# PSUM target of the warm-up matmuls in the two attention layers

A Trainium2 kernel in raw Bass, reviewed for correctness before it was run.

## The reference

~~~python
import numpy as np
import jax
import jax.numpy as jnp
def _softmax(x, axis=-1):
    return jax.nn.softmax(x, axis=axis)
def _gelu(x):
    return jax.nn.gelu(x, approximate=True)
def _silu(x):
    return jax.nn.silu(x)
def _sigmoid(x):
    return jax.nn.sigmoid(x)
def _layernorm(x, axis=-1, eps=1e-05):
    m = jnp.mean(x, axis=axis, keepdims=True)
    v = jnp.var(x, axis=axis, keepdims=True)
    return (x - m) / jnp.sqrt(v + eps)
def _scatter_add(tgt, idx, src, axis=0):
    return tgt.at[idx].add(src)
def _segment_sum(src, seg, n):
    return jax.ops.segment_sum(src, seg, n)
kernel_name = 'mk_xattn_ffn_d2_seqx_r4_57630e'
def setup_inputs(seed: int=0):
    np.random.seed(seed)
    _w = jnp.asarray
    def _rec_inputs():
        import jax
        import jax.numpy as jnp
        _rk = jax.random.key(seed)
        x = -0.0002928 + 1 * jax.random.normal(jax.random.fold_in(_rk, 1), (4, 512, 256), jnp.float32)
        _lenS = 512 - jax.random.randint(jax.random.fold_in(_rk, 7), (4,), 0, max(1, 512 // 4) + 1, jnp.int32)
        _lenS2 = 512 - jax.random.randint(jax.random.fold_in(_rk, 8), (4,), 0, max(1, 512 // 4) + 1, jnp.int32)
        _ctx_1024P = jax.random.normal(jax.random.fold_in(_rk, 11), (4, 16, 256), jnp.float32)
        _ctx_1024c = jax.random.dirichlet(jax.random.fold_in(_rk, 511), 0.3 * jnp.ones((16,), jnp.float32), (4, 512))
        _ctx_1024t = jnp.einsum('bsk,bkd->bsd', _ctx_1024c, _ctx_1024P)
        _ctx_1024t = _ctx_1024t * jax.lax.rsqrt(jnp.mean(jnp.square(_ctx_1024t)) + 1e-12) * 0.953939
        ctx_1024 = -1.39393e-06 + 0.999914 * (_ctx_1024t + 0.3 * jax.random.normal(jax.random.fold_in(_rk, 611), (4, 512, 256), jnp.float32))
        return (x, ctx_1024)
    x, ctx_1024 = _rec_inputs()
    def _L0_xattn_setup():
        import jax, jax.numpy as jnp
        import numpy as np
        ROPE_BASE = 10000.0
        def rotate_half(x):
            d = x.shape[-1] // 2
            return jnp.concatenate([-x[..., d:], x[..., :d]], axis=-1)
        def rope_cos_sin(seq_len, head_dim, dtype=jnp.float32):
            inv_freq = 1.0 / ROPE_BASE ** (jnp.arange(0, head_dim, 2, dtype=jnp.float32) / head_dim)
            t = jnp.arange(seq_len, dtype=jnp.float32)
            freqs = jnp.outer(t, inv_freq)
            emb = jnp.concatenate([freqs, freqs], axis=-1)
            return (jnp.cos(emb).astype(dtype), jnp.sin(emb).astype(dtype))
        def alibi_slopes(num_heads):
            return jnp.asarray([2.0 ** (-8.0 * i / num_heads) for i in range(1, num_heads + 1)], dtype=jnp.float32)
        key = jax.random.key(seed)
        k1, k2, k3 = jax.random.split(key, 3)
        B, T, H = (2, 512, 256)
        return {'q': jax.random.normal(k1, (B, T, H), dtype=jnp.float32), 'k': jax.random.normal(k2, (B, T, H), dtype=jnp.float32), 'v': jax.random.normal(k3, (B, T, H), dtype=jnp.float32), 'num_heads': 16}
    _L0_xattn_all = _L0_xattn_setup()
    _L0_xattn_in = {k: v for k, v in _L0_xattn_all.items() if k in ()}
    del _L0_xattn_all
    def _L0_ffn_setup():
        import jax, jax.numpy as jnp
        import numpy as np
        B, T, D, F, E = (2, 256, 256, 1024, 8)
        EPS = 1e-06
        key = jax.random.key(seed)
        k = jax.random.split(key, 5)
        scale = 0.02
        return {'x': jax.random.normal(k[0], (B, T, D), dtype=jnp.float32), 'rms_w': jnp.ones((D,), dtype=jnp.float32), 'gate_w': jax.random.normal(k[1], (E, D), dtype=jnp.float32) * scale, 'W1': jax.random.normal(k[2], (E, D, F), dtype=jnp.float32) * scale, 'b1': jnp.zeros((E, F), dtype=jnp.float32), 'W2': jax.random.normal(k[3], (E, F, D), dtype=jnp.float32) * scale, 'b2': jnp.zeros((E, D), dtype=jnp.float32)}
    _L0_ffn_all = _L0_ffn_setup()
    _L0_ffn_in = {k: v for k, v in _L0_ffn_all.items() if k in ('rms_w', 'gate_w', 'W1', 'b1', 'W2', 'b2')}
    del _L0_ffn_all
    def _L1_xattn_setup():
        import jax, jax.numpy as jnp
        import numpy as np
        HIDDEN = 256
        HEADS = 16
        D_K = HIDDEN // HEADS
        B, S = (2, 512)
        key = jax.random.key(seed)
        ks = jax.random.split(key, 11)
        sc = 1.0 / np.sqrt(HIDDEN)
        inp = {'q': jax.random.normal(ks[0], (B, S, HIDDEN), jnp.float32), 'k': jax.random.normal(ks[1], (B, S, HIDDEN), jnp.float32), 'v': jax.random.normal(ks[2], (B, S, HIDDEN), jnp.float32), 'Wq': jax.random.normal(ks[3], (HIDDEN, HIDDEN), jnp.float32) * sc, 'bq': jnp.zeros((HIDDEN,), jnp.float32), 'Wk': jax.random.normal(ks[4], (HIDDEN, HIDDEN), jnp.float32) * sc, 'bk': jnp.zeros((HIDDEN,), jnp.float32), 'Wv': jax.random.normal(ks[5], (HIDDEN, HIDDEN), jnp.float32) * sc, 'bv': jnp.zeros((HIDDEN,), jnp.float32), 'Wo': jax.random.normal(ks[6], (HIDDEN, HIDDEN), jnp.float32) * sc, 'bo': jnp.zeros((HIDDEN,), jnp.float32)}
        return inp
    _L1_xattn_all = _L1_xattn_setup()
    _L1_xattn_in = {k: v for k, v in _L1_xattn_all.items() if k in ('Wq', 'bq', 'Wk', 'bk', 'Wv', 'bv', 'Wo', 'bo')}
    del _L1_xattn_all
    def _L1_ffn_setup():
        import jax, jax.numpy as jnp
        import numpy as np
        N, T, D = (4, 1024, 256)
        NUM_EXPERTS = 8
        EXPERT_CAP = 2.0
        MLP_RATIO = 4
        HIDDEN = MLP_RATIO * D
        key = jax.random.key(seed)
        k1, k2, k3, k4 = jax.random.split(key, 4)
        x = jax.random.normal(k1, (N, T, D), dtype=jnp.float32)
        gate_w = jax.random.truncated_normal(k2, -2.0, 2.0, (D, NUM_EXPERTS), dtype=jnp.float32) * 0.02
        w1 = jax.random.normal(k3, (NUM_EXPERTS, D, HIDDEN), dtype=jnp.float32) * 0.02
        w2 = jax.random.normal(k4, (NUM_EXPERTS, HIDDEN, D), dtype=jnp.float32) * 0.02
        return {'x': x, 'gate_w': gate_w, 'w1': w1, 'w2': w2}
    _L1_ffn_all = _L1_ffn_setup()
    _L1_ffn_in = {k: v for k, v in _L1_ffn_all.items() if k in ('gate_w', 'w1', 'w2')}
    del _L1_ffn_all
    return {'x': x, 'ctx_1024': ctx_1024, 'L0_ffn_rms_w': _L0_ffn_in['rms_w'], 'L0_ffn_gate_w': _L0_ffn_in['gate_w'], 'L0_ffn_W1': _L0_ffn_in['W1'], 'L0_ffn_b1': _L0_ffn_in['b1'], 'L0_ffn_W2': _L0_ffn_in['W2'], 'L0_ffn_b2': _L0_ffn_in['b2'], 'L1_xattn_Wq': _L1_xattn_in['Wq'], 'L1_xattn_bq': _L1_xattn_in['bq'], 'L1_xattn_Wk': _L1_xattn_in['Wk'], 'L1_xattn_bk': _L1_xattn_in['bk'], 'L1_xattn_Wv': _L1_xattn_in['Wv'], 'L1_xattn_bv': _L1_xattn_in['bv'], 'L1_xattn_Wo': _L1_xattn_in['Wo'], 'L1_xattn_bo': _L1_xattn_in['bo'], 'L1_ffn_gate_w': _L1_ffn_in['gate_w'], 'L1_ffn_w1': _L1_ffn_in['w1'], 'L1_ffn_w2': _L1_ffn_in['w2']}
def reference(x, ctx_1024, L0_ffn_rms_w, L0_ffn_gate_w, L0_ffn_W1, L0_ffn_b1, L0_ffn_W2, L0_ffn_b2, L1_xattn_Wq, L1_xattn_bq, L1_xattn_Wk, L1_xattn_bk, L1_xattn_Wv, L1_xattn_bv, L1_xattn_Wo, L1_xattn_bo, L1_ffn_gate_w, L1_ffn_w1, L1_ffn_w2):
    import jax
    import jax.numpy as jnp
    def _L0_xattn_ref(q, k, v, num_heads):
        import jax, jax.numpy as jnp
        import numpy as np
        ROPE_BASE = 10000.0
        def rotate_half(x):
            d = x.shape[-1] // 2
            return jnp.concatenate([-x[..., d:], x[..., :d]], axis=-1)
        def rope_cos_sin(seq_len, head_dim, dtype=jnp.float32):
            inv_freq = 1.0 / ROPE_BASE ** (jnp.arange(0, head_dim, 2, dtype=jnp.float32) / head_dim)
            t = jnp.arange(seq_len, dtype=jnp.float32)
            freqs = jnp.outer(t, inv_freq)
            emb = jnp.concatenate([freqs, freqs], axis=-1)
            return (jnp.cos(emb).astype(dtype), jnp.sin(emb).astype(dtype))
        def alibi_slopes(num_heads):
            return jnp.asarray([2.0 ** (-8.0 * i / num_heads) for i in range(1, num_heads + 1)], dtype=jnp.float32)
        B, T, H = q.shape
        nh = num_heads
        hd = H // nh
        q = q.reshape(B, T, nh, hd)
        k = k.reshape(B, T, nh, hd)
        v = v.reshape(B, T, nh, hd)
        cos, sin = rope_cos_sin(T, hd, q.dtype)
        cos = cos[None, :, None, :]
        sin = sin[None, :, None, :]
        q = q * cos + rotate_half(q) * sin
        k = k * cos + rotate_half(k) * sin
        rel = jnp.arange(T)[None, :] - jnp.arange(T)[:, None]
        bias = alibi_slopes(nh)[:, None, None] * rel.astype(q.dtype)
        scale = 1.0 / jnp.sqrt(jnp.asarray(hd, dtype=q.dtype))
        scores = jnp.einsum('bqhd,bkhd->bhqk', q, k) * scale + bias[None]
        attn = jax.nn.softmax(scores, axis=-1)
        out = jnp.einsum('bhqk,bkhd->bqhd', attn, v)
        return out.reshape(B, T, H)
    def _L0_ffn_ref(x, rms_w, gate_w, W1, b1, W2, b2):
        import jax, jax.numpy as jnp
        import numpy as np
        B, T, D, F, E = (2, 256, 256, 1024, 8)
        EPS = 1e-06
        ms = jnp.mean(x * x, axis=-1, keepdims=True)
        xn = x * jax.lax.rsqrt(ms + EPS) * rms_w
        logits = jnp.einsum('btd,ed->bte', xn, gate_w)
        scores = jax.nn.softmax(logits, axis=-1)
        top1_idx = jnp.argmax(scores, axis=-1)
        top1_score = jnp.max(scores, axis=-1)
        out = jnp.zeros_like(xn)
        for e in range(E):
            h = jax.nn.silu(jnp.einsum('btd,df->btf', xn, W1[e]) + b1[e])
            ye = jnp.einsum('btf,fd->btd', h, W2[e]) + b2[e]
            out = jnp.where((top1_idx == e)[..., None], ye, out)
        return out * top1_score[..., None]
    def _L1_xattn_ref(q, k, v, Wq, bq, Wk, bk, Wv, bv, Wo, bo):
        import jax, jax.numpy as jnp
        import numpy as np
        HIDDEN = 256
        HEADS = 16
        D_K = HIDDEN // HEADS
        B, S = (2, 512)
        bs = q.shape[0]
        def proj(x, W, b):
            y = x @ W.T + b
            return y.reshape(bs, -1, HEADS, D_K).transpose(0, 2, 1, 3)
        qh, kh, vh = (proj(q, Wq, bq), proj(k, Wk, bk), proj(v, Wv, bv))
        scores = jnp.einsum('bhqd,bhkd->bhqk', qh, kh) / jnp.sqrt(jnp.float32(D_K))
        attn = jax.nn.softmax(scores, axis=-1)
        x = jnp.einsum('bhqk,bhkd->bhqd', attn, vh)
        x = x.transpose(0, 2, 1, 3).reshape(bs, -1, HEADS * D_K)
        return x @ Wo.T + bo
    def _L1_ffn_ref(x, gate_w, w1, w2):
        import jax, jax.numpy as jnp
        import numpy as np
        N, T, D = (4, 1024, 256)
        NUM_EXPERTS = 8
        EXPERT_CAP = 2.0
        MLP_RATIO = 4
        HIDDEN = MLP_RATIO * D
        x = x.astype(jnp.float32)
        n, t, d = x.shape
        k = int(EXPERT_CAP * t / NUM_EXPERTS)
        scores = jnp.einsum('ntd,de->nte', x, gate_w)
        probs = jax.nn.softmax(scores, axis=-1)
        probs = jnp.transpose(probs, (0, 2, 1))
        g, m = jax.lax.top_k(probs, k)
        xin = jax.vmap(lambda xb, mb: xb[mb])(x, m)
        h = jax.nn.gelu(jnp.einsum('nekd,edf->nekf', xin, w1))
        h = jnp.einsum('nekf,efd->nekd', h, w2)
        weighted = g[..., None] * h
        flat_idx = (m + jnp.arange(n, dtype=m.dtype)[:, None, None] * t).reshape(-1)
        out = jnp.zeros((n * t, d), dtype=jnp.float32).at[flat_idx].add(weighted.reshape(-1, d))
        out = out.reshape(n, t, d)
        return out.astype(jnp.bfloat16)
    x = x + _L0_xattn_ref(_layernorm(x, axis=-1), ctx_1024, ctx_1024, 16)
    x = x + _L0_ffn_ref(_layernorm(x, axis=-1), L0_ffn_rms_w, L0_ffn_gate_w, L0_ffn_W1, L0_ffn_b1, L0_ffn_W2, L0_ffn_b2)
    x = x + _L1_xattn_ref(_layernorm(x, axis=-1), ctx_1024, ctx_1024, L1_xattn_Wq, L1_xattn_bq, L1_xattn_Wk, L1_xattn_bk, L1_xattn_Wv, L1_xattn_bv, L1_xattn_Wo, L1_xattn_bo)
    x = x + _L1_ffn_ref(_layernorm(x, axis=-1), L1_ffn_gate_w, L1_ffn_w1, L1_ffn_w2)
    return x
_drawn_inputs = setup_inputs
def setup_inputs(seed=0):
    import zlib
    import numpy as np
    out = dict(_drawn_inputs(seed))
    spreads = {'L0_ffn_rms_w': (1.0, 0.6),
     'L0_ffn_b1': (0.0, 0.8),
     'L0_ffn_b2': (0.0, 0.509),
     'L1_xattn_bq': (0.0, 0.514),
     'L1_xattn_bk': (0.0, 0.8),
     'L1_xattn_bv': (0.0, 0.1),
     'L1_xattn_bo': (0.0, 0.1)}
    factors = {'L0_ffn_W1': 3.303,
     'L0_ffn_W2': 3.098,
     'L1_ffn_gate_w': 3.48,
     'L1_ffn_w1': 3.086,
     'L1_ffn_w2': 3.009}
    for name, (base, spread) in spreads.items():
        noise = np.random.default_rng([zlib.crc32(name.encode()), seed]).standard_normal(out[name].shape)
        drawn = base * np.exp(spread * noise) if base else spread * noise
        out[name] = jnp.asarray(drawn.astype(out[name].dtype))
    for name, factor in factors.items():
        out[name] = (out[name] * factor).astype(out[name].dtype)
    return out
~~~

## The kernel before

This version failed with a data race:

~~~text
PsumBankConflict: PSUM bank conflict (core 0): Activation READ(ps_misc) and the earlier PE WRITE(ps_misc) both use PSUM bank 7, partitions 0-31, and nothing orders them: the earlier instruction is PE instruction #17 and engine Activation is only synchronized with PE instructions through #8. Two engines may not access one 2048-byte PSUM bank within the same 32-partition quadrant at the same time, reads included and whether or not their bytes overlap (here partitions 0-127 on PE and 0-127 on Activation): the bank is one single-ported RAM per partition and the hardware does not arbitrate. On trn2 the NEFF runs to completion and NRT reports TRAINIUM_NC_ERROR_TYPE_PSUM_COLLISION (NRT_EXEC_COMPLETED_WITH_ERR, code 1004), a colliding read can return corrupted data and a colliding Activation or DVE write is mostly dropped; measured for every pairing of a PE write, an Activation read or write and a DVE read or write in one block, clean across quadrants and across banks. Order the two with a semaphore wait, or put them on different banks. (neuron-cc's scheduler fences such pairs, in a pass concourse does not run; Tile serializes the accesses to each PSUM bank.)
Prior Instruction I-439 :  PE Matmult out=[dt.float32@ps_misc_set:[[512, 128], [1, 128]]] in=[dt.float32@ident_set:[[128, 128], [1, 128]], dt.float32@ident_set:[[128, 128], [1, 128]]] start_tensor_calc=True stop_tensor_calc=True tile_size=(128, 128) tile_position=(0, 0) 
[cut]
~~~

Parts that the change does not touch are left out, as marked.

~~~python
from contextlib import ExitStack
import concourse.bass as bass
from concourse import mybir
ALU = mybir.AluOpType
ACT = mybir.ActivationFunctionType
AX = mybir.AxisListType
F32 = mybir.dt.float32
F32R = mybir.dt.float32r
BF16 = mybir.dt.bfloat16
I32 = mybir.dt.int32
U32 = mybir.dt.uint32
P = 128
B, T, D = 4, 512, 256
H, HD = 16, 16
E, F = 8, 1024
NT = B * T // P
TB = T // P
DC = D // P
FC = F // P
HG = 4
NG = H // HG
SLOTS = B * NG
STEPS = SLOTS * TB
VW = 32
PAIR = 2
HALF_P = P // 2
QK_ROWS = 3 * HD
BIAS_ROWS = 4
MAX_ROWS = 2 * PAIR
AHEAD = 8
SEL_TILES = B * T // P + E - 1
CAP = 2 * T // E
LN_EPS = 1e-5
RMS_EPS = 1e-6
RSQRT_MAGIC = float(0x5F3759DF)
# ... lines 36 to 112 left out
def attention(nc, m, layer, dram):
# ... lines 114 to 117 left out
    M_ROWS = QK_ROWS + n_bias
    S_ROWS = M_ROWS + MAX_ROWS
    NV = 2 if layer == 0 else B
    with ExitStack() as ctx:
        def sb(name, shape, dt):
            return ctx.enter_context(nc.sbuf_tensor(f"a{layer}_{name}", shape, dt))
        def sem(name):
            return m.ctx.enter_context(nc.semaphore(f"a{layer}_{name}"))
# ... lines 126 to 194 left out
        x = m.x
        misc = m.ps_misc
        ring = m.ps_ring
        n_const = 2
# ... lines 199 to 207 left out
        def bank(job):
            return ring[:, index[job]] if layer == 1 and job in first else misc
        def groups(b, part):
            if b == 0:
# ... lines 212 to 256 left out
        with nc.Block() as block:
            @block.sync
            def _(sp):
# ... lines 260 to 287 left out
                                sp.wait_ge(k_first, 48)
                            sp.wait_ge(q_first, 96)
                        else:
                            if layer == 0:
                                sp.wait_ge(k_stored, 48 * b)
                            for j in range(2):
                                sp.wait_ge(q_stored[j], 48 * b)
                        if b >= 2:
                            sp.wait_ge(st_full, 8 * NG * (b - 1))
                    elif b >= 2:
                        sp.wait_ge(mx_full, 8 * (NG * (b - 1) + groups(b, part)[0]) + 1)
                    if layer == 1 and b >= 2:
                        load_keys(b, part)
                    for par in range(2):
                        rows_in_place(qa, q_scr, b, part, par).then_inc(landed(b, part), 16)
                        if layer == 0:
                            rows_in_place(ka, k_scr, b, part, par).then_inc(landed(b, part), 16)
                def load_max(s):
                    b, g = s // NG, s % NG
                    sp.wait_ge(misc_free, index["m", s] + 1)
                    if b >= 2:
                        sp.wait_ge(st_full, 8 * (s - 2 * NG + 1))
                    for par in range(2):
                        rows = slice(par * HALF_P + M_ROWS, par * HALF_P + S_ROWS)
                        sp.dma_start(qa[rows, b % 2, g].bitcast(F32),
                                     max_t[MAX_ROWS * par:MAX_ROWS * (par + 1), s % 2].bitcast(F32).unsqueeze(1).to_broadcast([MAX_ROWS, PAIR, T])).then_inc(max_in[s % 2], 16)
                if layer == 0:
                    load_x(0)
                    sp.dma_start(m.ident[:], dram["ident"]).then_inc(m.ident_in, 16)
                    sp.dma_start(ctx_t[:, 0], dram["ctx_t"][0].rearrange("p (c t) -> p c t", c=DC)).then_inc(ctx_in[0], 16)
                    sp.dma_start(cos_t[:], dram["cos_t"]).then_inc(consts_in, 16)
                    sp.dma_start(sin_t[:], dram["sin_t"]).then_inc(consts_in, 16)
                    sp.dma_start(ctx_v[:, 0], dram["ctx"][0].rearrange("p (j d) -> p j d", j=TB)).then_inc(ctx_in[0], 16)
                    for b in range(1, B):
                        load_x(b)
                    load_ctx(1)
                else:
                    load_y(0)
                    load_y(1)
                    load_keys(0, 0)
                    load_keys(0, 1)
                    load_y(2)
                    load_y(3)
                    load_keys(0, 2)
                if layer == 0:
                    sp.wait_ge(k_ready, 1)
                    store_keys(sp, 0)
                sp.wait_ge(q_ready, 2)
                for i in range(2):
                    store_queries(sp, i)
                for part in range(3):
                    load(0, part)
                if layer == 1:
                    for part in range(2):
                        load_keys(1, part)
                for t in steps:
                    for b in range(1, B):
                        if layer == 0 and b >= 2 and t == 16 * b - 38:
                            load_ctx(b)
                    for job in ended.get((t, 1), []):
                        if job[0] == "m":
                            load_max(job[1])
                    for b in range(1, B):
                        for part in range(2):
                            if t == 16 * b - 15 + 4 * part:
                                load(b, part)
            @block.gpsimd
            def _(pool):
                chain = Counter(pool, pool_chain)
                pool.memset(vaug[:, :, :, :, HD:HD + 1], 1.0)
                pool.memset(vaug[:, :, :, :, HD + 1:VW], 0.0).then_inc(vaug_set, 1)
                def constant_rows(piece):
                    f, g0, g1 = ((0, 0, 1), (0, 1, NG), (1, 0, NG))[piece]
                    kinds = ((ka, QK_ROWS, "k_bias"), (qa, QK_ROWS, "q_bias"))[:2 if layer == 0 else 0] + ((ka, M_ROWS, "k_select"),)
                    for dst, at, name in kinds:
                        for par in range(2):
                            src = dram[name] if name == "k_select" else dram[name][par]
                            pool.dma_start(dst[par * HALF_P + at:par * HALF_P + at + 4, f, g0:g1].rearrange("r g p t -> r (g p t)"),
                                           src[:, g0:g1].rearrange("r g p t -> r (g p t)")).then_inc(rows_in[piece % 2], 16)
                constant_rows(0)
                def queries(i):
                    split_queries(pool, chain, i)
                    if i >= 2:
                        pool.wait_ge(q_ready, i + 1)
                        store_queries(pool, i)
                def keys(b):
                    rotated_keys(pool, chain, b)
                    if b:
                        pool.wait_ge(k_ready, b + 1)
                        store_keys(pool, b)
                def values(b):
                    if b >= 2:
                        pool.wait_ge(pv_done, 16 * (b - 1))
                    pool.wait_ge(vaug_set, 1)
                    pool.wait_ge(ctx_in[b % 2], 16 * n_ctx * (b // 2 + 1))
                    pool.tensor_copy(vaug[:, b % 2, :, :, 0:HD], ctx_v[:, b % 2].rearrange("p j (h d) -> p j h d", d=HD)).then_inc(v_ready, 1)
                if layer == 0:
                    pool.wait_ge(consts_in, 16 * n_const)
                    queries(0)
                    constant_rows(1)
                    values(0)
                    pool.wait_ge(stats_done, 2)
                else:
                    constant_rows(1)
                for t in steps:
                    if t == -4:
                        constant_rows(2)
                    if layer == 0:
                        for b in range(1, B):
                            if t == max(16 * b - 33, -AHEAD):
                                keys(b)
                            if t == 16 * b - 13:
                                values(b)
                    for pos in range(2):
                        for job in ended.get((t, pos), []):
                            if job[0] == "q":
                                queries(job[1])
                            if job[0] == "o" and layer == 0:
                                s = job[1]
                                b, g = s // NG, s % NG
                                pool.wait_ge(misc_free, index[job] + 1)
                                xs = x[:, TB * b:TB * (b + 1), g * HG * HD:(g + 1) * HG * HD]
                                pool.tensor_tensor(xs, xs, att[:, s % 2], ALU.add).then_inc(att_added, 1)
                    if layer == 1:
                        for b in range(B):
                            if t == max(16 * b - 12, -2):
                                pool.wait_ge(xn_ready, 4 * (b + 1))
                                pool.wait_ge(bo_ready, 1)
                                xs = x[:, TB * b:TB * (b + 1)]
                                pool.tensor_tensor(xs, xs, bo[:].unsqueeze(1).to_broadcast([P, TB, D]), ALU.add).then_inc(att_added, 1)
            @block.tensor
            def _(pe):
                def job_m(job, n):
                    s = job[1]
                    pe.wait_ge(neg_ready, s + 1)
                    for qt in range(TB):
                        ins = pe.transpose(misc[0:2 * MAX_ROWS, qt * P:(qt + 1) * P],
                                           neg_max[:, s % 2, qt].rearrange("p a c h -> p (a c h)").bitcast(F32), m.ident[:])
                    return ins
                def job_o(job, n):
                    s = job[1]
                    pe.wait_ge(out_copied, s + 1)
                    for qt in range(TB):
                        ins = pe.transpose(misc[:, qt * P:(qt + 1) * P], out_sb[:, s % 2, qt * P:(qt + 1) * P], m.ident[:])
                    return ins
                def job_xt(job, n):
                    i = job[1]
                    to = bank(job)
                    pe.wait_ge(xn_ready, 2 * (i + 1))
                    for c in range(DC):
                        for j in range(2):
                            ins = pe.transpose(to[:, (2 * c + j) * P:(2 * c + j + 1) * P], xn[:, i % 2, j, c * P:(c + 1) * P], m.ident[:])
                    return ins
                def job_q1(job, o):
                    i = job[1]
                    if o == 0:
                        pe.wait_ge(misc_free, index["qt", i] + 1)
                    for c in range(DC):
                        ins = pe.matmul(bank(job)[:, 2 * o * P:2 * (o + 1) * P], wq[:, c, o * P:(o + 1) * P], xnt[:, i % 2, c], start=(c == 0), stop=(c == DC - 1))
                    return ins
                def values(n):
                    b, half = n // 2, n % 2
                    if n >= 2:
                        pe.wait_ge(v_ready, n - 1)
                    for jj in range(2):
                        j = 2 * half + jj
                        for c in range(DC):
                            ins = pe.matmul(ring[:, 4 + n % 2, jj * D:(jj + 1) * D], ctx_t[:, b, c, j * P:(j + 1) * P], wv[:, c], start=(c == 0), stop=(c == DC - 1))
                    ins.then_inc(v_full, 1)
                def bias_out():
                    for c in range(DC):
                        ins = pe.matmul(m.ps_out[:, 0:D], m.bv_t[:, c:c + 1].to_broadcast([P, P]), wo[:, c], start=(c == 0), stop=(c == DC - 1))
                    ins.then_inc(bo_full, 1)
                def keep_awake(n):
                    for _ in range(n):
                        pe.matmul(misc[:, 0:P], m.ident[:], m.ident[:], start=True, stop=True)
                def job_at(job, n):
                    _, b, c = job
                    pe.wait_ge(misc_free, index["o", NG * b + NG - 1] + 1)
                    for qt in range(TB):
                        ins = pe.transpose(misc[:, qt * P:(qt + 1) * P], att[:, qt, c * P:(c + 1) * P], m.ident[:])
                    return ins
                def job_a(job, jj):
                    _, b, half = job
                    qt = 2 * half + jj
                    pe.wait_ge(misc_free, index["at", b, 1] + 1)
                    for c in range(DC):
                        ins = pe.matmul(misc[:, jj * D:(jj + 1) * D], att_t[:, c, qt * P:(qt + 1) * P], wo[:, c], start=(c == 0), stop=(c == DC - 1))
                    return ins
                run = {"m": job_m, "o": job_o, "at": job_at, "a": job_a,
                       "q": job_xt if layer == 0 else job_q1, "qt": job_xt}
                last_piece = {"a": 1, "q": layer}
                def piece(job, n):
                    if n == 0 and index[job] and not (layer == 1 and job in first):
                        pe.wait_ge(misc_free, index[job])
                    ins = run[job[0]](job, n)
                    if n == last_piece.get(job[0], 0):
                        ins.then_inc(misc_full, 1)
                def take_unit(kind, n):
                    at = place[kind, n]
                    if at >= 3:
                        was, k = owner[at - 3]
                        pe.wait_ge(mx_read if was == "m" else exp_done, k + 1)
                    return unit(kind, n)
                def maxima_scores(n):
                    if not 0 <= n < 2 * STEPS:
                        return
                    s, w = n // 8, n % 8
                    p, qt = w // TB, w % TB
                    b, g = s // NG, s % NG
                    for part in range(2 if b else 3):
                        if w == 0 and g == groups(b, part)[0]:
                            if s == 0:
                                pe.wait_ge(first_loaded, 64)
                            else:
                                pe.wait_ge(loaded[part if b else part - 1], 64 * (b + 1))
                            if s in row_pieces:
                                piece = row_pieces.index(s)
                                pe.wait_ge(rows_in[piece % 2], 32 * n_kinds * (piece // 2 + 1))
                    to = take_unit("m", n)
                    for par in range(2):
                        rows = slice(par * HALF_P, par * HALF_P + M_ROWS)
                        ins = pe.matmul(to[:, par], qa[rows, b % 2, g, p, qt * P:(qt + 1) * P], ka[rows, b % 2, g, p], start=True, stop=True)
                    ins.then_inc(mx_full, 1)
                def scores(n):
                    if not 0 <= n < 2 * STEPS:
                        return
                    t, p = n // 2, n % 2
                    s, kc = t // TB, t % TB
                    b, g = s // NG, s % NG
                    if kc == 0 and p == 0:
                        pe.wait_ge(max_in[s % 2], 32 * (s // 2 + 1))
                    to = take_unit("s", n)
                    for par in range(2):
                        rows = slice(par * HALF_P, par * HALF_P + S_ROWS)
                        ins = pe.matmul(to[:, par], ka[rows, b % 2, g, p, kc * P:(kc + 1) * P], qa[rows, b % 2, g, p], start=True, stop=True)
                    ins.then_inc(st_full, 1)
                def weigh(t, half):
                    if not 0 <= t < STEPS:
                        return
                    s, kc = t // TB, t % TB
                    b, g = s // NG, s % NG
                    cols = slice(half * T // 2, (half + 1) * T // 2)
                    if half == 0:
                        pe.wait_ge(exp_done, 2 * t + 2)
                        if kc == 0:
                            pe.wait_ge(v_ready, b + 1 if layer == 0 else 2 * (b + 1))
                            if layer == 1:
                                pe.wait_ge(vaug_set, 1)
                            if s:
                                pe.wait_ge(out_copied, s)
                    for h in range(HG):
                        ins = pe.matmul(m.ps_out[VW * h:VW * (h + 1), cols], vaug[:, b % NV, kc, HG * g + h], probs[:, t % 3, h, cols],
                                        start=(kc == 0 and half == 0), stop=(kc == TB - 1 and half == 1), skip_group_check=True)
                    if half == 1:
                        ins.then_inc(pv_done, 1)
                pe.wait_ge(m.ident_in, 16)
                if layer == 1:
                    pe.wait_ge(m.a1_consts_in, 80)
                    for n in range(4):
                        values(n)
                for job in first:
                    for n in range(last_piece.get(job[0], 0) + 1):
                        piece(job, n)
                if layer == 1:
                    for n in range(4, 2 * B):
                        values(n)
                    bias_out()
                    keep_awake(24)
                    pe.wait_ge(misc_free, len(first))
                    pe.wait_ge(v_ready, 2 * B)
                    pe.wait_ge(bo_ready, 1)
                if layer == 0:
                    keep_awake(30)
                for t in steps:
                    for half in range(2):
                        scores(2 * t + half)
                        maxima_scores(2 * (t + AHEAD) + half)
                        weigh(t - 1, half)
                        for job, n in pieces.get((t, half), []):
                            piece(job, n)
            @block.scalar
            def _(act):
                def act_job(job):
                    if job[0] in ("o", "a"):
                        return
                    act.wait_ge(misc_full, index[job] + 1)
                    if job[0] == "m":
                        s = job[1]
                        if s >= 2:
                            act.wait_ge(max_in[s % 2], 32 * (s // 2))
                        nc.scalar.copy(max_t[:, s % 2], misc[0:2 * MAX_ROWS]).then_inc(misc_free, 1)
                    elif job[0] == "qt":
                        nc.scalar.copy(xnt[:, job[1] % 2], bank(job)[:].rearrange("p (c t) -> p c t", c=DC)).then_inc(misc_free, 1)
                    elif job[0] == "q":
                        i = job[1]
                        if i >= 2:
                            act.wait_ge(q_ready, max(i - 1, 2))
                        src = bank(job)[:].rearrange("p (c t) -> p c t", c=DC)
                        if layer == 0:
                            nc.scalar.copy(qx[:, i % 2], src).then_inc(misc_free, 1)
                        else:
                            to = qst[:, i, 0] if i < 2 else qx[:, i % 2]
                            for o in range(DC):
                                ins = nc.scalar.activation(to[:, o], src[:, o], ACT.Identity, bias=bqk[:, 0, o:o + 1])
                            ins.then_inc(misc_free, 1)
                    elif job[0] == "at":
                        _, b, c = job
                        if b:
                            act.wait_ge(misc_full, index["a", b - 1, 1] + 1)
                        nc.scalar.copy(att_t[:, c], misc[:]).then_inc(misc_free, 1)
                def normed(i, j):
                    act.wait_ge(stats_done, (1 if i < 2 else 2) if layer == 0 else min(i // 2 + 1, 3))
                    if i >= 2:
                        act.wait_ge(misc_full, index[norm_kind, i - 2] + 1)
                    k = 2 * i + j
                    to, of = xn[:, i % 2, j], x[:, k]
                    if layer == 0:
                        to = to.rearrange("p (d e h) -> p h e d", e=2, d=HD)
                        of = of.rearrange("p (h e d) -> p h e d", e=2, d=HD)
                    nc.scalar.activation(to, of, ACT.Identity, bias=neg_mean[:, k:k + 1], scale=rstd[:, k:k + 1]).then_inc(xn_ready, 1)
                def values(n):
                    b, half = n // 2, n % 2
                    act.wait_ge(v_full, n + 1)
                    nc.scalar.copy(vaug[:, b, 2 * half:2 * half + 2, :, 0:HD], ring[:, 4 + n % 2].rearrange("p (j h d) -> p j h d", j=2, d=HD)).then_inc(v_ready, 1)
                if layer == 1:
                    nc.scalar.activation(exp_first[:], m.ident[:, 0:1], ACT.Exp)
                    act.wait_ge(m.a1_consts_in, 80)
                    act.wait_ge(vaug_set, 1)
                    for n in range(4):
                        values(n)
                for job in first:
                    if job == (norm_kind, 0):
                        for i in range(2):
                            for j in range(2):
                                normed(i, j)
                    act_job(job)
                if layer == 1:
                    for n in range(4, 2 * B):
                        values(n)
                for t in steps:
                    for i in range(2, 2 * B):
                        for j in range(2):
                            if t == max(q_at[i] - 4 + j, steps[0]):
                                normed(i, j)
                    for half in range(2):
                        n = 2 * t + half
                        if 0 <= t < STEPS:
                            act.wait_ge(st_full, n + 1)
                            if t >= 3:
                                act.wait_ge(pv_done, t - 2)
                            nc.scalar.activation(probs[:, t % 3, 2 * half:2 * half + 2], unit("s", n), ACT.Exp, scale=HD ** -0.5).then_inc(exp_done, 1)
                        if half == 1 and t >= TB and t % TB == 0 and t // TB <= SLOTS:
# ... lines 641 to 643 left out
                            act.wait_ge(pv_done, TB * (s + 1))
                            nc.scalar.copy(out_sb[:, s % 2], m.ps_out[:]).then_inc(out_copied, 1)
                        for job in ended.get((t, half), []):
                            act_job(job)
            @block.vector
            def _(dve):
# ... lines 650 to 669 left out
                def dve_job(job):
# ... lines 671 to 673 left out
                    if job[0] == "o":
                        s = job[1]
                        b, g = s // NG, s % NG
                        o = misc[:].rearrange("p (j h w) -> p j h w", j=TB, w=VW)
                        chain.link(dve.reciprocal(rden[:], o[:, :, :, HD]))
                        if layer == 0:
# ... lines 680 to 685 left out
                    else:
# ... lines 687 to 689 left out
                        xs = x[:, TB * b + 2 * half:TB * b + 2 * half + 2]
                        dve.tensor_tensor(xs, misc[:].rearrange("p (j d) -> p j d", j=2), xs, ALU.add).then_inc(misc_free, 1)
                def maxima(n):
                    if not 0 <= n < 2 * STEPS:
# ... lines 694 to 713 left out
                else:
# ... lines 715 to 723 left out
                    dve.wait_ge(bo_full, 1)
                    dve.tensor_tensor(bo[:], m.ps_out[:, 0:D], m.bo[:], ALU.add).then_inc(bo_ready, 1)
                tile_stats(1 if layer == 0 else 2, B)
                for t in steps:
# ... lines 728 to 733 left out
def moe_top1(nc, m, dram):
    def kept(name, shape, dt):
        return m.between.enter_context(nc.sbuf_tensor(f"a1_{name}", shape, dt))
# ... lines 737 to 741 left out
    with ExitStack() as ctx:
        def sb(name, shape, dt):
            return ctx.enter_context(nc.sbuf_tensor(f"e0_{name}", shape, dt))
        def sem(name):
            return m.ctx.enter_context(nc.semaphore(f"e0_{name}"))
# ... lines 747 to 836 left out
        N_KEYS = B * DC
# ... lines 838 to 846 left out
        with nc.Block() as block:
# ... lines 848 to 887 left out
            def _(act):
# ... lines 889 to 898 left out
                act.dma_start(m.bqk[:], dram["bqk"]).then_inc(wk_in, 16)
                nc.scalar.activation(minus[:], m.ident[:], ACT.Identity, scale=-1.0)
                for b in range(1, B):
                    load_ctx(b)
# ... lines 903 to 926 left out
                for b in range(2, B):
                    store_keys(act, b)
                nc.scalar.activation(silu_first[:], m.ident[:, 0:1], ACT.Silu)
                def turn_of_loop(it, ks=range(2)):
                    for k in ks:
# ... lines 932 to 943 left out
            def _(pe):
                def keep_awake(n):
                    for _ in range(n):
                        pe.matmul(m.ps_st[:, 3, 0:P], m.ident[:], m.ident[:], start=True, stop=True)
                def keys(u):
                    b, o = u // DC, u % DC
# ... lines 950 to 953 left out
                    for c in range(DC):
                        ins = pe.matmul(key_bank(u), wk[:, c, o * P:(o + 1) * P], m.ctx_t[:, b, c], start=(c == 0), stop=False, skip_group_check=True)
                    ins.then_inc(k_full, 1)
                def keys_rest(u):
                    pe.wait_ge(k_high, u + 1)
                    pe.matmul(key_bank(u), minus[:], kst[:, u // DC, 0, u % DC], start=False, stop=True, skip_group_check=True).then_inc(k_rest, 1)
                keep_awake(20)
                pe.wait_ge(wk_in, 32)
                keys(0)
                keys(1)
                for r in range(NT // 2 + 2):
                    if r < NT // 2:
# ... lines 966 to 968 left out
                        for c in range(DC):
                            for j in range(2):
                                ins = pe.transpose(m.ps_st[:, r % 4, (2 * c + j) * P:(2 * c + j + 1) * P], xn[:, 2 * r + j, c * P:(c + 1) * P], m.ident[:])
                        ins.then_inc(xt_full, 1)
                    if r < 2:
# ... lines 974 to 977 left out
                    for j in range(2):
                        i = 2 * (r - 2) + j
                        for c in range(DC):
                            ins = pe.matmul(m.ps_out[:, i * E:(i + 1) * E], xnt[:, (r - 2) % 4, c, j], gate[:, c], start=(c == 0), stop=(c == DC - 1))
                    ins.then_inc(logits_full, 1)
                keys_rest(0)
# ... lines 984 to 991 left out
                for i in range(NT - 1):
                    pe.matmul(m.ps_misc[:, (i + 1) * E:NT * E].rearrange("p (n e) -> p n e", e=E), ones_b[:],
                              onehot_b[:, i:i + 1].to_broadcast([P, NT - 1 - i, E]), start=(i == 0), stop=False, skip_group_check=True)
                pe.matmul(m.ps_misc[:, 0:NT * E], upper_b[:], flat, start=False, stop=True, skip_group_check=True)
                for i in range(NT):
                    ins = pe.matmul(m.ps_max[:, 0, 0:E], ones_b[:], onehot_b[:, i], start=(i == 0), stop=(i == NT - 1))
# ... lines 998 to 1007 left out
                def turn(k):
                    for c in range(DC):
                        ins = pe.transpose(m.ps_misc[:, c * P:(c + 1) * P], xs[:, k, c * P:(c + 1) * P], m.ident[:])
                    return ins
                keys_rest(N_KEYS - 1)
# ... lines 1013 to 1044 left out
            def _(dve):
# ... lines 1046 to 1064 left out
                dve.wait_ge(logits_full, NT // 2)
                lg = m.ps_out[:, 0:NT * E].rearrange("p (n e) -> p n e", e=E)
                chain.link(dve.tensor_copy(logits[:], lg))
                chain.link(dve.tensor_reduce(top[:], logits[:], AX.X, ALU.max))
# ... lines 1069 to 1127 left out
def moe_top_k(nc, m, dram):
    with ExitStack() as ctx:
        def sb(name, shape, dt):
            return ctx.enter_context(nc.sbuf_tensor(f"e1_{name}", shape, dt))
        def sem(name):
            return m.ctx.enter_context(nc.semaphore(f"e1_{name}"))
        x = m.x
        NE = B * E
        PICKS = 2 * NE
        PAIRS = NT // 2
        HALF = DC * F
        QUARTER = HALF // 2
# ... lines 1140 to 1200 left out
        dve_chain = sem("dve_chain")
        y_bank = (m.ps_out, m.ps_misc)
        def weight_low_ready(eng, part, e):
            if e == 0:
# ... lines 1205 to 1207 left out
        with nc.Block() as block:
# ... lines 1209 to 1291 left out
            def _(pe):
                def keep_awake(n):
                    for _ in range(n):
                        pe.matmul(m.ps_st[:, 3, 0:P], m.ident[:], m.ident[:], start=True, stop=True)
                keep_awake(38)
                for r in range(PAIRS + 1):
                    if r < PAIRS:
# ... lines 1299 to 1301 left out
                        for j in range(2):
                            for c in range(DC):
                                ins = pe.transpose(m.ps_st[:, r % 4, (DC * j + c) * P:(DC * j + c + 1) * P], xn[:, 2 * r + j, c * P:(c + 1) * P], m.ident[:])
                        ins.then_inc(xt_full, 1)
                    if r == 0:
# ... lines 1307 to 1309 left out
                    for j in range(2):
                        i = 2 * (r - 1) + j
                        for c in range(DC):
                            ins = pe.matmul(m.ps_out[:, i * E:(i + 1) * E], xnt[:, (r - 1) % 4, j, c], gate[:, c], start=(c == 0), stop=(c == DC - 1))
                    ins.then_inc(logits_full, 1)
                keep_awake(14)
                pe.wait_ge(picks_ready, 1)
                for j in range(2):
                    ins = pe.transpose(m.ps_misc[0:PICKS, j * P:(j + 1) * P], prob_j[:, j].rearrange("p h b e -> p (h b e)"), m.ident[:])
                ins.then_inc(picks_turned, 1)
                keep_awake(100)
                pe.wait_ge(picks_ready, 2)
                pe.transpose(m.ps_out[:, 0:PICKS], best[:], m.ident[0:PICKS, 0:PICKS])
                pe.transpose(m.ps_out[:, PICKS:2 * PICKS], best_tok[:], m.ident[0:PICKS, 0:PICKS]).then_inc(picks_turned, 1)
                pe.wait_ge(picks_ready, 3)
                for what in range(2):
                    ins = pe.matmul(m.ps_misc[:, what * NE:(what + 1) * NE], turned[:], picks[:, what, 1], start=True, stop=True)
                ins.then_inc(picks_turned, 1)
                def turn(e):
# ... lines 1329 to 1331 left out
                    for c in range(DC):
                        for b in range(B):
                            ins = pe.transpose(m.ps_max[:, c, b * P:(b + 1) * P], xg[:, e % 2, b, c * P:(c + 1) * P], m.ident[:])
                    ins.then_inc(x_full, 1)
                keep_awake(34)
# ... lines 1337 to 1365 left out
            def _(dve):
# ... lines 1367 to 1376 left out
                dve.wait_ge(logits_full, PAIRS)
                lg = m.ps_out[:, 0:NT * E].rearrange("p (n e) -> p n e", e=E)
                chain.link(dve.tensor_reduce(top[:], lg, AX.X, ALU.max))
                dve.tensor_tensor(work[:], lg, top[:].unsqueeze(2).to_broadcast([P, NT, E]), ALU.subtract).then_inc(max_off, 1)
# ... lines 1381 to 1397 left out
                dve.wait_ge(picks_turned, 2)
                dve.tensor_copy(picks[:], m.ps_out[:, 0:2 * PICKS].rearrange("p (w h n) -> p w h n", w=2, h=2)).then_inc(picks_ready, 1)
                dve.wait_ge(picks_turned, 3)
                other = [m.ps_misc[:, what * NE:(what + 1) * NE] for what in range(2)]
# ... lines 1402 to 1448 left out
def setup(nc, ctx, dram):
# ... lines 1450 to 1452 left out
    m.x = ctx.enter_context(nc.sbuf_tensor("x_res", [P, NT, D], F32))
    m.ident = ctx.enter_context(nc.sbuf_tensor("ident", [P, P], F32))
    m.score = ctx.enter_context(nc.sbuf_tensor("score", [P, NT], F32))
    m.ps_ring = ctx.enter_context(nc.psum_tensor("ps_ring", [P, 6, 512], F32))
    m.ps_max = m.ps_ring[:, 0:2]
    m.ps_st = m.ps_ring[:, 2:6]
    m.ps_out = ctx.enter_context(nc.psum_tensor("ps_out", [P, 512], F32))
    m.ps_misc = ctx.enter_context(nc.psum_tensor("ps_misc", [P, 512], F32))
    m.ident_in = ctx.enter_context(nc.semaphore("ident_in"))
    for name, shape in (("q_scr", (B, 3, D, T)), ("k_scr", (B, 3, D, T)),
                        ("ys", (B * T + SEL_TILES * P, D)), ("xl", (B * T, D)), ("acc", (B * T, D))):
        dram[name] = nc.dram_tensor(f"scratch_{name}", shape, F32).ap()
# ... lines 1465 to 1471 left out
def shape_constants(np):
# ... lines 1473 to 1491 left out
    return {
        "cos_t": cos, "sin_t": sin,
        "ident": np.eye(P, dtype=f),
        "k_bias": k_bias, "q_bias": q_bias, "k_select": k_select.reshape(MAX_ROWS, NG, PAIR, T),
        "upper": np.triu(np.ones((P, P), f), 1),
# ... lines 1497 to 1530 left out
def kernel(**inputs):
# ... lines 1532 to 1537 left out
    for name, a in {**laid_out(np, inputs), **shape_constants(np)}.items():
        arrays[f"in_{name}"] = a
        dram[name] = nc.dram_tensor(f"in_{name}", a.shape, _mybir.dt.from_np(a.dtype), kind="ExternalInput").ap()
    dram["out"] = nc.dram_tensor("out_x", (B, T, D), F32, kind="ExternalOutput").ap()
# ... lines 1542 to 1544 left out
~~~

## The change

The attention kernel issues dummy identity matmuls to keep TensorE busy, and so at full clock, between its opening projections and its main step loop. The change chooses the PSUM bank that these dummies write by layer. Layer 0 uses the attention output bank `ps_out`, which is idle until the first weighted sum. Layer 1 keeps `ps_misc`, because its `ps_out` holds the output-bias product at that point.

~~~diff
--- before.py
+++ after.py
@@ -459,9 +459,9 @@
                         ins = pe.matmul(m.ps_out[:, 0:D], m.bv_t[:, c:c + 1].to_broadcast([P, P]), wo[:, c], start=(c == 0), stop=(c == DC - 1))
                     ins.then_inc(bo_full, 1)
                 def keep_awake(n):
                     for _ in range(n):
-                        pe.matmul(misc[:, 0:P], m.ident[:], m.ident[:], start=True, stop=True)
+                        pe.matmul((misc if layer else m.ps_out)[:, 0:P], m.ident[:], m.ident[:], start=True, stop=True)
                 def job_at(job, n):
                     _, b, c = job
                     pe.wait_ge(misc_free, index["o", NG * b + NG - 1] + 1)
                     for qt in range(TB):
~~~

## The check

The check is the build for the chip, then a run in the instruction-level simulator with its race detector on. The run must end, and the outputs must be finite and agree with the reference within bounds. The ways it can end:

A. it passes
B. a data race: two accesses to the same memory (SBUF, PSUM or DRAM) that nothing orders, a PSUM bank conflict among them
C. a semaphore race: a wait that different increments can meet, or an increment or clear that is not ordered with a wait and can change what the wait sees
D. deadlock or hang: instructions wait on each other for ever, whether the build finds the cycle, the simulator stops, or the run times out
E. NaN or inf turns up in an output or on the way
F. wrong values: finite, but they differ from the reference by more than the check allows
G. a read of memory that was never written or still holds another tile's data, or an access out of bounds
H. the build refuses the kernel: no space, an operand or instruction that the hardware rules do not allow, or a check of the builder such as low-precision accumulation
I. the chip stops the program with an error

## The review, before the run

**What failed before.** In layer 0, `bank(job)` always returns `misc`, so the opening query transposes go to `ps_misc`. Two such jobs of four transposes make PE #1 to #8. ScalarE waits with `act.wait_ge(misc_full, index[job] + 1)`, which orders it only through #8. The `keep_awake(30)` matmuls came next on the same bank with no wait on `misc_free`. #17 is one of them, so the reported pair is fully explained by this loop.

**Layer 0 after the change, `ps_out` (bank 6).**
- Writers are `keep_awake(30)` and then `weigh`, both on TensorE and in program order.
- The visible reader is `nc.scalar.copy(out_sb[:, s % 2], m.ps_out[:])`. It comes after `act.wait_ge(pv_done, TB * (s + 1))`. The first such wait is for 4, and `pv_done` rises only on weigh matmuls issued after all 30 dummies, so ScalarE is ordered behind them.
- The other `ps_out` user in attention is `bias_out` with its VectorE read. PE issues `bias_out` under `if layer == 1`.
- Attention for layer 0 appears to be the first block, so no earlier reader of bank 6 is left over.

**Accumulation state.** The dummies set written bits on columns 0 to 127 in all four quadrants. `weigh` at `kc == 0 and half == 0` uses `start=True` for each `h`, on partitions 32h to 32h+31. The Trainium skill's PSUM page says such a matmul clears the bits of the whole bank for the quadrants it writes. Columns 0 to 255 are therefore overwritten, and half 1 with `start=False` finds clear bits and overwrites too. No dummy value survives into the sum. Each dummy is a closed group (`start=True, stop=True`), and `weigh` carries `skip_group_check=True`.

**Layer 0, `ps_misc` (bank 7).** With the dummies gone, the next PE write there is a job piece, which waits with `pe.wait_ge(misc_free, index[job])`. That covers ScalarE's copies of both opening jobs.

**Layer 1, `ps_misc`.** The opening jobs go to `ring[:, index[job]]`, and the value projections use ring banks 4 and 5. Nothing has put data for a reader into `misc` when `keep_awake(24)` runs. Later readers wait on `misc_full`, which later PE instructions increment. Using `ps_out` here would have raced VectorE's `m.ps_out[:, 0:D]` read after `bo_full`. The conditional avoids that, and `pe.wait_ge(bo_ready, 1)` guards the later reuse by `weigh`.

**Layer 1, ring reuse.** `misc_free >= len(first)`, `v_ready >= 2 * B` and `bo_ready >= 1` come before the first score units, so the ring is drained first.

**Other `keep_awake` helpers.** Both MoE blocks define their own, on `ps_st[:, 3]`.
- The leading runs come before any transpose in their block.
- In the top-k block, r = 7 transposes into that bank. The r = 8 logits matmuls consume `xnt` slot 7 % 4, so they need the copy out of the bank to be complete before `keep_awake(14)`. The wait itself is in elided lines.
- The runs of 100 and 34 come before any new reader of that bank.

**Operands and shapes.** `m.ident` is fenced by `pe.wait_ge(m.ident_in, 16)`. The output is `[128, 128]` fp32 in one bank. `misc if layer else m.ps_out` selects between two PSUM tensors of the same shape, and `layer` is 0 or 1.

**Counts checked.**
- `max_in` gets 32 per set, against waits of `32 * (s // 2 + 1)`.
- `rows_in` gets 96 per piece in layer 0, against `32 * n_kinds` with three kinds.
- The change adds or removes no increment or wait.

**Least trust.** Two places rest on code not shown. The first is the fence between blocks, which layer 1's `misc` dummies and the MoE dummies rely on. The second is `rows_in[0]`, shared by pieces 0 and 2; it needs PE's wait for piece 0 to precede `constant_rows(2)` at t == -4. Neither is touched, but the earlier stop came before the simulator could exercise most of the program.

**Numerics.** Dummy results are never read, so output values do not change.

Chances: A 0.88, B 0.05, C 0.02, D 0.01, E 0.005, F 0.02, G 0.005, H 0.005, I 0.005.

Forecast: A

## The result

The version failed with a semaphore race.

~~~text
SemaphoreRace: PE (I-4705) waits for semaphore $193 a1_loaded0 >= 64, which can be met by SP (I-4401) (incremented it to 48), SP (I-4402) (incremented it to 64) and also by SP (I-4405) (incremented it to 80), SP (I-4406) (incremented it to 96): on hardware the wait may pass after either.
~~~

## The repair

A later version passed the same check. Against the failing version:

~~~diff
--- before.py
+++ after.py
@@ -286,23 +286,25 @@
                         if b == 0:
                             if layer == 0:
                                 sp.wait_ge(k_first, 48)
                             sp.wait_ge(q_first, 96)
                         else:
                             if layer == 0:
                                 sp.wait_ge(k_stored, 48 * b)
                             for j in range(2):
                                 sp.wait_ge(q_stored[j], 48 * b)
-                        if b >= 2:
+                        if b == 1:
+                            sp.wait_ge(mx_full, 8 + 1)
+                        elif b >= 2:
                             sp.wait_ge(st_full, 8 * NG * (b - 1))
-                    elif b >= 2:
+                    elif b:
                         sp.wait_ge(mx_full, 8 * (NG * (b - 1) + groups(b, part)[0]) + 1)
-                    if layer == 1 and b >= 2:
+                    if layer == 1 and b:
                         load_keys(b, part)
                     for par in range(2):
                         rows_in_place(qa, q_scr, b, part, par).then_inc(landed(b, part), 16)
                         if layer == 0:
                             rows_in_place(ka, k_scr, b, part, par).then_inc(landed(b, part), 16)
                 def load_max(s):
                     b, g = s // NG, s % NG
                     sp.wait_ge(misc_free, index["m", s] + 1)
                     if b >= 2:
@@ -331,21 +333,18 @@
                     load_keys(0, 2)
                 if layer == 0:
                     sp.wait_ge(k_ready, 1)
                     store_keys(sp, 0)
                 sp.wait_ge(q_ready, 2)
                 for i in range(2):
                     store_queries(sp, i)
                 for part in range(3):
                     load(0, part)
-                if layer == 1:
-                    for part in range(2):
-                        load_keys(1, part)
                 for t in steps:
                     for b in range(1, B):
                         if layer == 0 and b >= 2 and t == 16 * b - 38:
                             load_ctx(b)
                     for job in ended.get((t, 1), []):
                         if job[0] == "m":
                             load_max(job[1])
                     for b in range(1, B):
                         for part in range(2):
~~~

## Which parts matter

Each of these was run through the same check:

- only the part of the repair at lines 295 to 299 (from `if b >= 2:`) of the failing version: failed with a semaphore race, as before
- only the part of the repair at lines 340 to 342 (from `if layer == 1:`) of the failing version: deadlocked ("DeadlockException: Deadlock detected! / simulate(): machine quiescent with 13 timeline(s) still parked — deadlock: /   core 0 I-4421: parked on SemWait { wait: SyncWait { sync_type: semaphore, id: 199, ant_name: Some("a1_misc_free"), wait_mode: sem_ge_imm, wait_value: Some(17), wait_reg: None }, receive_overhead_ns: 0 }")

## Why

**The fault.** In layer 1 two rounds of loads are in flight on one semaphore, and nothing makes the second round wait until PE has passed its wait for the first. The SP lines are:

`for part in range(3):` / `load(0, part)`

followed at once by

`if layer == 1:` / `for part in range(2):` / `load_keys(1, part)`.

PE's wait is `pe.wait_ge(loaded[part if b else part - 1], 64 * (b + 1))`. So `loaded[0]` serves part 1 of batch 0 (wait 64) and part 0 of batch 1 (wait 128).

**The arithmetic.** In layer 1 the visible query loads add two increments of 16, or 32 per round. The other 32 of the 64 must come from `load_keys`, whose body is left out. In SP's order `loaded[0]` then goes:

- `load_keys(0, 1)`: 16, 32
- `load(0, 1)`: 48, 64
- `load_keys(1, 0)`: 80, 96

The message agrees. I-4401 and I-4402 reach 48 and 64. I-4403 and I-4404 are skipped, which fits the two loads of `load(0, 2)` on the other semaphore. I-4405 and I-4406 reach 80 and 96. Between I-4402 and I-4405 SP waits for nothing that PE does after its wait for 64. Increments of the later loads can therefore help to meet that wait while a load of batch 0 is unfinished. `loaded[1]` has the same form with `load_keys(0, 2)`, `load(0, 2)` and `load_keys(1, 1)`; the message names only `loaded0`.

The missing wait is explained by the buffers. From b = 2 on, `load` waits on `st_full` or `mx_full` before it reuses a half of `qa` and `ka`. Batch 1 is the first user of its half, so no reuse wait was written. The semaphore was already being used a second time.

**The repair.** The two parts are needed together.

- Removing the early `load_keys(1, part)` takes away the reported increments. Run alone, it deadlocked, because `if layer == 1 and b >= 2:` never loads batch 1's keys.
- In that run `loaded[0]` stops at 32 + 32 + 32 = 96 before batch 2. If part 0 starts at group 0, PE reaches the wait for 128 at n = 32, which is t = 8. The next increments come from `load(2, 0)`, which SP reaches at t = 17 and which first waits for `st_full >= 32`. PE would bring `st_full` to 32 only at t = 15, after the place where it is stuck. The printed waiter on `a1_misc_free` is then downstream of that; the message does not name its engine.
- The part in `load` moves the keys to `if layer == 1 and b:` and adds `sp.wait_ge(mx_full, 8 + 1)`. The ninth `mx_full` increment is n = 8, so s = 1, w = 0. PE issues it after the wait for 64, provided that part 1 of batch 0 starts at group 1 (`groups` is left out). `elif b:` adds such a wait for part 1, at a group that `groups` sets. Run alone, this part still failed with the same race, because the early calls remained.

This is a cure: with such group bounds, the second round is issued only after the first wait has been passed.

**What has nothing to do with it.** The `keep_awake` change touches neither the semaphore nor the loads. The PSUM conflict of the version before stopped the run in its opening jobs, and this run got as far as layer 1.

**Not settled.** The first part was not split, so it is not shown whether moving the keys would do without the new `mx_full` waits. Layer 0 had no such wait for b = 1 and no layer 0 semaphore is named; what orders it lies partly in left-out lines.

## On a chip

Yes, depending on timing: PE could pass the wait for 64 on early completions of batch 1's key loads and read `qa` rows of batch 0 that have not landed, giving wrong maxima and scores. This rests on the Trainium skill's page "DMA: Bandwidth & Descriptors", which says that two DMAs in flight on one semaphore can satisfy a wait early, with stale data observed on trn2. No chip run of this kernel is shown.

## The review in hindsight

The PSUM part of the review held: the run got past the old conflict, and the later version that passed keeps the changed line. The miss is in "Counts checked", which covers `max_in` and `rows_in` and never reaches `loaded`, and then rests on "The change adds or removes no increment or wait". That assumes that untouched code had been proved, although the same review says "the earlier stop came before the simulator could exercise most of the program".

It asked the right question of `rows_in[0]`, "shared by pieces 0 and 2", but not of `loaded`, which is shared in the same way by batches 0 and 1.

The visible lines were enough to suspect this, although the body of `load_keys` is left out. The wait asks for 64 per round, and layer 1's query loads in `load` add 32, so `load_keys` must add the rest to the same semaphore. `load_keys(1, part)` follows `load(0, part)` with no visible wait on PE between them. The guards `if b >= 2:` and `elif b >= 2:` show that `load` has no `st_full` or `mx_full` wait for batch 1.

## What to carry to other kernels

When a DMA semaphore is used for more than one round and each round has its own wait, check that the first increment of each round is issued only by an engine that is ordered after the full count of the round before or after a wait for it, whichever engine passed that wait. A guard written for buffer reuse starts with the first reuse of the buffer, while the semaphore may already be in its second round, so check the first prefetch separately. When the earlier version stopped early in the program, review the later code as unproved, even if the change does not touch it.
